# Softmax normalisation moved onto probabilities on GpSimd; attention output produced already transposed by column-tiled P·V matmuls

A Trainium2 kernel in raw Bass, reviewed for correctness before it was run.

## The reference

~~~python
import numpy as np
import jax
import jax.numpy as jnp
def _softmax(x, axis=-1):
    return jax.nn.softmax(x, axis=axis)
def _gelu(x):
    return jax.nn.gelu(x, approximate=True)
def _silu(x):
    return jax.nn.silu(x)
def _sigmoid(x):
    return jax.nn.sigmoid(x)
def _layernorm(x, axis=-1, eps=1e-05):
    m = jnp.mean(x, axis=axis, keepdims=True)
    v = jnp.var(x, axis=axis, keepdims=True)
    return (x - m) / jnp.sqrt(v + eps)
def _scatter_add(tgt, idx, src, axis=0):
    return tgt.at[idx].add(src)
def _segment_sum(src, seg, n):
    return jax.ops.segment_sum(src, seg, n)
kernel_name = 'mk_xattn_seq_d1_seqx_r4_87768b'
def setup_inputs(seed: int=0):
    np.random.seed(seed)
    _w = jnp.asarray
    def _rec_inputs():
        import jax
        import jax.numpy as jnp
        _rk = jax.random.key(seed)
        x = -0.0003929 + 0.9999 * jax.random.normal(jax.random.fold_in(_rk, 1), (8, 112, 512), jnp.float32)
        _lenS = 112 - jax.random.randint(jax.random.fold_in(_rk, 7), (8,), 0, max(1, 112 // 4) + 1, jnp.int32)
        _lenS2 = 375 - jax.random.randint(jax.random.fold_in(_rk, 8), (8,), 0, max(1, 375 // 4) + 1, jnp.int32)
        _ctx_2048P = jax.random.normal(jax.random.fold_in(_rk, 11), (8, 16, 512), jnp.float32)
        _ctx_2048c = jax.random.dirichlet(jax.random.fold_in(_rk, 511), 0.3 * jnp.ones((16,), jnp.float32), (8, 375))
        _ctx_2048t = jnp.einsum('bsk,bkd->bsd', _ctx_2048c, _ctx_2048P)
        _ctx_2048t = _ctx_2048t * jax.lax.rsqrt(jnp.mean(jnp.square(_ctx_2048t)) + 1e-12) * 0.953939
        ctx_2048 = -8.57375e-05 + 0.999917 * (_ctx_2048t + 0.3 * jax.random.normal(jax.random.fold_in(_rk, 611), (8, 375, 512), jnp.float32))
        _validS = jnp.arange(112)[None, :] < _lenS[:, None]
        _validS2 = jnp.arange(375)[None, :] < _lenS2[:, None]
        _causal = jnp.tril(jnp.ones((112, 112), dtype=bool))
        mask_BxS2_bf1 = jnp.ones((8, 375), dtype=bool)
        return (x, ctx_2048, mask_BxS2_bf1)
    x, ctx_2048, mask_BxS2_bf1 = _rec_inputs()
    def _L0_xattn_setup():
        import jax, jax.numpy as jnp
        import numpy as np
        HIDDEN = 512
        HEADS = 16
        HEAD_DIM = HIDDEN // HEADS
        LN_EPS = 1e-05
        GATE_INIT = 0.5
        def _layer_norm(x, gamma, beta):
            mu = jnp.mean(x, axis=-1, keepdims=True)
            var = jnp.mean(jnp.square(x - mu), axis=-1, keepdims=True)
            return (x - mu) * jax.lax.rsqrt(var + LN_EPS) * gamma + beta
        key = jax.random.key(seed)
        ks = jax.random.split(key, 8)
        B, T_TEXT, T_AUDIO = (4, 512, 375)
        s = 0.02
        return {'hidden_states': jax.random.normal(ks[0], (B, T_TEXT, HIDDEN), jnp.float32), 'audio_kv': jax.random.normal(ks[1], (B, T_AUDIO, HIDDEN), jnp.float32), 'audio_attention_mask': jnp.ones((B, T_AUDIO), dtype=bool), 'Wq': jax.random.normal(ks[2], (HIDDEN, HIDDEN), jnp.float32) * s, 'Wk': jax.random.normal(ks[3], (HIDDEN, HIDDEN), jnp.float32) * s, 'Wv': jax.random.normal(ks[4], (HIDDEN, HIDDEN), jnp.float32) * s, 'Wo': jax.random.normal(ks[5], (HIDDEN, HIDDEN), jnp.float32) * s, 'ln_gamma': jnp.ones((HIDDEN,), jnp.float32), 'ln_beta': jnp.zeros((HIDDEN,), jnp.float32), 'gate': jnp.array([GATE_INIT], jnp.float32)}
    _L0_xattn_all = _L0_xattn_setup()
    _L0_xattn_in = {k: v for k, v in _L0_xattn_all.items() if k in ('Wq', 'Wk', 'Wv', 'Wo', 'ln_gamma', 'ln_beta', 'gate')}
    del _L0_xattn_all
    return {'x': x, 'ctx_2048': ctx_2048, 'mask_BxS2_bf1': mask_BxS2_bf1, 'L0_xattn_Wq': _L0_xattn_in['Wq'], 'L0_xattn_Wk': _L0_xattn_in['Wk'], 'L0_xattn_Wv': _L0_xattn_in['Wv'], 'L0_xattn_Wo': _L0_xattn_in['Wo'], 'L0_xattn_ln_gamma': _L0_xattn_in['ln_gamma'], 'L0_xattn_ln_beta': _L0_xattn_in['ln_beta'], 'L0_xattn_gate': _L0_xattn_in['gate']}
def reference(x, ctx_2048, mask_BxS2_bf1, L0_xattn_Wq, L0_xattn_Wk, L0_xattn_Wv, L0_xattn_Wo, L0_xattn_ln_gamma, L0_xattn_ln_beta, L0_xattn_gate):
    import jax
    import jax.numpy as jnp
    def _L0_xattn_ref(hidden_states, audio_kv, audio_attention_mask, Wq, Wk, Wv, Wo, ln_gamma, ln_beta, gate):
        import jax, jax.numpy as jnp
        import numpy as np
        HIDDEN = 512
        HEADS = 16
        HEAD_DIM = HIDDEN // HEADS
        LN_EPS = 1e-05
        GATE_INIT = 0.5
        def _layer_norm(x, gamma, beta):
            mu = jnp.mean(x, axis=-1, keepdims=True)
            var = jnp.mean(jnp.square(x - mu), axis=-1, keepdims=True)
            return (x - mu) * jax.lax.rsqrt(var + LN_EPS) * gamma + beta
        B, Tt, D = hidden_states.shape
        Ta = audio_kv.shape[1]
        scale = HEAD_DIM ** (-0.5)
        a = _layer_norm(audio_kv, ln_gamma, ln_beta)
        Q = (hidden_states @ Wq.T).reshape(B, Tt, HEADS, HEAD_DIM).transpose(0, 2, 1, 3)
        K = (a @ Wk.T).reshape(B, Ta, HEADS, HEAD_DIM).transpose(0, 2, 1, 3)
        V = (a @ Wv.T).reshape(B, Ta, HEADS, HEAD_DIM).transpose(0, 2, 1, 3)
        scores = jnp.einsum('bhtd,bhsd->bhts', Q, K) * scale
        mask = audio_attention_mask[:, None, None, :]
        scores = jnp.where(mask, scores, jnp.float32(-jnp.inf))
        attn = jax.nn.softmax(scores, axis=-1)
        out = jnp.einsum('bhts,bhsd->bhtd', attn, V)
        out = out.transpose(0, 2, 1, 3).reshape(B, Tt, D)
        out = out @ Wo.T
        return hidden_states + jnp.tanh(gate) * out
    x = _L0_xattn_ref(x, ctx_2048, mask_BxS2_bf1, L0_xattn_Wq, L0_xattn_Wk, L0_xattn_Wv, L0_xattn_Wo, L0_xattn_ln_gamma, L0_xattn_ln_beta, L0_xattn_gate)
    return x
_drawn_inputs = setup_inputs
def setup_inputs(seed=0):
    import zlib
    import numpy as np
    out = dict(_drawn_inputs(seed))
    spreads = {'L0_xattn_ln_gamma': (1.0, 0.6), 'L0_xattn_ln_beta': (0.0, 0.8)}
    factors = {'L0_xattn_Wq': 8.0, 'L0_xattn_Wk': 8.0}
    for name, (base, spread) in spreads.items():
        noise = np.random.default_rng([zlib.crc32(name.encode()), seed]).standard_normal(out[name].shape)
        drawn = base * np.exp(spread * noise) if base else spread * noise
        out[name] = jnp.asarray(drawn.astype(out[name].dtype))
    for name, factor in factors.items():
        out[name] = (out[name] * factor).astype(out[name].dtype)
    return out
~~~

## The kernel before

This version passed the check below.

Parts that the change does not touch are left out, as marked.

~~~python
from contextlib import ExitStack
import concourse.bass as bass
from concourse import mybir
F32 = mybir.dt.float32
F32R = mybir.dt.float32r
U8 = mybir.dt.uint8
ALU = mybir.AluOpType
ACT = mybir.ActivationFunctionType
AX = mybir.AxisListType
HEADS = 16
PER_QUAD = 4
EPS = 1e-5
MASKED = 2.0 ** 127 * 1.5
LEAST_MAX = -(2.0 ** 126)
DMA = 16
def build(nc, x, xT, ctx_in, mask4, wqT, wkT, wvT, woT, gamma, beta, gate, masks_dram, out):
    B, T, D = x.shape
    S = ctx_in.shape[1]
    C = 3
    P = S // C
    KB = D // 128
    HD = D // HEADS
    Q = HEADS // PER_QUAD
    SCALE = float(HD) ** -0.5
    LOOPS = (B - 4) // 2
    PACKED = 3 * HD + 1
    SE = S + S % 2
    assert P * C == S and Q == KB and PER_QUAD * HD == 128 and B % 2 == 0 and B >= 6 and PER_QUAD * HD + C * T <= 512
    with ExitStack() as stack:
        def sb(name, shape, dt=F32):
            return stack.enter_context(nc.sbuf_tensor(name, shape, dt))
        def sem(name):
            return stack.enter_context(nc.semaphore(name))
        ident = sb("ident", [128, 128])
        raw = sb("raw", [128, 2, KB, D])
        wk_hi, wk_lo = sb("wk_hi", [128, KB, D], F32R), sb("wk_lo", [128, KB, D], F32R)
# ... lines 37 to 43 left out
        bias_k = sb("bias_k", [128, Q])
        bias_v = sb("bias_v", [128, Q])
        z = sb("z", [P, C, D])
        stats = sb("stats", [P, C, 6])
# ... lines 48 to 61 left out
        z_first = v[:, 1, :, :]
        probs = sb("probs", [128, 2, PER_QUAD, S])
        probs_t = sb("probs_t", [P, PER_QUAD, C, T])
        row_max = sb("row_max", [T, 2, PER_QUAD])
        nbias = sb("nbias", [T, 2, PER_QUAD])
        row_sum = sb("row_sum", [T, 2, PER_QUAD])
        row_inv = sb("row_inv", [T, 2, PER_QUAD])
        o_sb = sb("o_sb", [T, 2, 128])
        ot_hi = sb("ot_hi", [128, 2, Q, T], F32R)
        ot_lo = sb("ot_lo", [128, 2, Q, T], F32R)
        rows = sb("rows", [T, D])
        mask_u8 = rows[0:B, :].bitcast(U8)[:, 0:PER_QUAD * S]
        ps_s = stack.enter_context(nc.psum_tensor("ps_s", [128, PER_QUAD, 512], F32))
        ps_t = stack.enter_context(nc.psum_tensor("ps_t", [128, 2, 512], F32))
        ps = stack.enter_context(nc.psum_tensor("ps", [128, 2, 512], F32))
        SPARE = 512 - PER_QUAD * HD
        ps_o = ps_t[0:T, 0, SPARE:512]
        ps_ot = ps_t[:, 1, SPARE:SPARE + T]
        ctx_loaded, xt_loaded, x_loaded = sem("ctx_loaded"), sem("xt_loaded"), sem("x_loaded")
        ctx1_loaded = sem("ctx1_loaded")
        small_loaded, mask_loaded = sem("small_loaded"), sem("mask_loaded")
        raw_loaded = [sem(f"raw_loaded{i}") for i in range(2)]
        mask_stored = sem("mask_stored")
        k_packed = [sem(f"k_packed{q}") for q in range(Q)]
        q_packed = [sem(f"q_packed{q}") for q in range(Q)]
        out_stored = sem("out_stored")
        z_done, k_done, v_done, q_done = sem("z_done"), sem("k_done"), sem("v_done"), sem("q_done")
        bias_done, s_done, t_done = sem("bias_done"), sem("s_done"), sem("t_done")
        o_done, ot_done, y_done = sem("o_done"), sem("ot_done"), sem("y_done")
        zh_ready, kh_ready, qh_ready, oh_ready = sem("zh_ready"), sem("kh_ready"), sem("qh_ready"), sem("oh_ready")
        v_ready, exp_ready, pt_ready, gate_ready = sem("v_ready"), sem("exp_ready"), sem("pt_ready"), sem("gate_ready")
        wh_ready, xh0_ready = sem("wh_ready"), sem("xh0_ready")
        zl_ready, kl_ready, ql_ready, ol_ready = sem("zl_ready"), sem("kl_ready"), sem("ql_ready"), sem("ol_ready")
        y_ready, on_ready, max_ready, nbias_ready = sem("y_ready"), sem("on_ready"), sem("max_ready"), sem("nbias_ready")
        inv_ready, stats_ready, mv_ready, ln_stats = sem("inv_ready"), sem("stats_ready"), sem("mv_ready"), sem("ln_stats")
        bias_ready, wl_ready, mask_ready = sem("bias_ready"), sem("wl_ready"), sem("mask_ready")
        xl0_ready = sem("xl0_ready")
        ident_zero, ident_ready, consts_ready = sem("ident_zero"), sem("ident_ready"), sem("consts_ready")
        var_ready, rstd_ready, z_ready = sem("var_ready"), sem("rstd_ready"), sem("z_ready")
        xh_ready, xl_ready = sem("xh_ready"), sem("xl_ready")
        def fixed(eng, value):
            return value if isinstance(value, int) else eng.to_reg(value)
        def odd_slot(j):
            return 2 * j + 1
        def even_slot(j):
            return 2 * j + 2
        block = stack.enter_context(nc.Block())
        @block.sync
        def _(sp):
# ... lines 111 to 120 left out
            def pack_k(q, b):
# ... lines 122 to 124 left out
                sp.dma_start(kp[3 * HD:3 * HD + 1, PER_QUAD * q:PER_QUAD * (q + 1), 0:S].bitcast(F32),
                             masks_dram[b].rearrange("(o g s) -> o g s", o=1, g=PER_QUAD)).then_inc(k_packed[q], DMA)
            def next_q(b, q, par_next, pair_next):
                count = fixed(sp, 4 * b + q + 1)
                sp.wait_ge(mask_stored, DMA)
                sp.wait_ge(s_done, count)
                count = fixed(sp, 4 * pair_next + q + 1)
                sp.wait_ge(mask_stored, DMA)
                sp.wait_ge(ql_ready, count)
                pack_q(q, par_next)
            def next_k(b, q):
                count = fixed(sp, 4 * (b - 1) + q + 1)
                sp.wait_ge(mask_stored, DMA)
                sp.wait_ge(s_done, count)
                count = fixed(sp, 4 * b + q + 1)
                sp.wait_ge(mask_stored, DMA)
                sp.wait_ge(kl_ready, count)
                pack_k(q, b)
            def slot(b, par_next, pair_next, first=False, last=False, xt_pair=None, load_ahead=True):
                if not first:
                    next_k(b, 3)
# ... lines 146 to 148 left out
                if xt_pair is not None:
                    count = fixed(sp, xt_pair - 1)
                    sp.wait_ge(mask_stored, DMA)
                    sp.wait_ge(xl_ready, count)
                    load_xt(xt_pair)
                if not last:
                    next_q(b, 0, par_next, pair_next)
                if not first:
                    count = fixed(sp, b)
                    sp.wait_ge(mask_stored, DMA)
                    sp.wait_ge(y_ready, count)
                    sp.dma_start(out[b - 1], rows[:, :]).then_inc(out_stored, DMA)
                if not last:
# ... lines 162 to 164 left out
                if not first:
                    count = fixed(sp, DMA * b)
                    sp.wait_ge(mask_stored, DMA)
                    sp.wait_ge(out_stored, count)
                sp.dma_start(rows[:, :], x[b]).then_inc(x_loaded, DMA)
                if not last:
                    next_k(b + 1, 1)
                    next_q(b, 3, par_next, pair_next)
                    if load_ahead:
                        count = fixed(sp, 4 * (b + 3))
                        sp.wait_ge(mask_stored, DMA)
                        sp.wait_ge(z_done, count)
                        load_ctx(b + 3)
                    next_k(b + 1, 2)
# ... lines 179 to 184 left out
            sp.wait_ge(mask_ready, 1)
            sp.dma_start(masks_dram, probs[0:B, 0, :, :].rearrange("b g s -> b (g s)")).then_inc(mask_stored, DMA)
            sp.wait_ge(wl_ready, KB)
            load_weight(0, wvT)
# ... lines 189 to 212 left out
            slot(B - 1, 0, 0, last=True)
            sp.wait_ge(y_ready, B)
            sp.dma_start(out[B - 1], rows[:, :]).then_inc(out_stored, DMA)
            sp.wait_ge(out_stored, DMA * B)
        @block.tensor
        def _(pe):
# ... lines 219 to 222 left out
            def project_k(q, par, bank, ks=range(KB)):
# ... lines 224 to 227 left out
                if ks[-1] == KB - 1:
                    mm.then_inc(k_done, 1)
            def project_v(c, par, bank, ks=range(KB)):
                for k in ks:
# ... lines 232 to 234 left out
                if ks[-1] == KB - 1:
                    mm.then_inc(v_done, 1)
            def project_q(q, bank, ks=range(KB)):
                for k in ks:
# ... lines 239 to 241 left out
                if ks[-1] == KB - 1:
                    mm.then_inc(q_done, 1)
            def project_out(par, bank, ks=range(KB)):
                for k in ks:
                    mm = part3(ps[0:T, bank, 0:D], (ot_hi[:, par, k, :], ot_lo[:, par, k, :]),
                               (wo_hi[:, k, :], wo_lo[:, k, :]), k == 0, k == KB - 1)
                if ks[-1] == KB - 1:
                    mm.then_inc(y_done, 1)
            def transpose_z(k, dst, src=z):
                for c in range(C):
                    mm = nc.tensor.transpose(dst[:, P * c:P * (c + 1)], src[:, c, 128 * k:128 * (k + 1)],
                                             ident[0:P, 0:P])
                mm.then_inc(z_done, 1)
            def sum_bias(i):
                for q in range(Q):
                    for k in range(KB):
                        mm = nc.tensor.matmul(ps_t[:, i, q:q + 1], raw[:, i, k, 128 * q:128 * (q + 1)],
                                              bet[:, k:k + 1], start=(k == 0), stop=(k == KB - 1))
                mm.then_inc(bias_done, 1)
            def scores(b, q, first=False):
                pe.wait_ge(k_packed[q], 4 * DMA * (b + 1))
                pe.wait_ge(q_packed[q], 3 * DMA * (b + 1))
                for g in range(PER_QUAD):
                    if not first:
                        pe.wait_ge(exp_ready, 4 * (4 * b + q - 1) + g + 1)
                    h = PER_QUAD * q + g
                    mm = nc.tensor.matmul(ps_s[0:T, g, 0:SE], qp[0:PACKED, h, :], kp[0:PACKED, h, :],
                                          start=True, stop=True)
                mm.then_inc(s_done, 1)
            def transpose_p(n, par, g):
                for c in range(C):
                    mm = nc.tensor.transpose(ps_t[0:P, g % 2, T * c:T * (c + 1)],
                                             probs[0:T, par, g, P * c:P * (c + 1)], ident[0:T, 0:T])
                mm.then_inc(t_done, 1)
            def transpose_first(n, par, first=False):
                pe.wait_ge(exp_ready, 4 * n + 1)
                if not first:
                    pe.wait_ge(pt_ready, 4 * n - 1)
                    pe.wait_ge(on_ready, n)
                transpose_p(n, par, 0)
                pe.wait_ge(exp_ready, 4 * n + 2)
                if not first:
                    pe.wait_ge(pt_ready, 4 * n)
                    pe.wait_ge(ol_ready, n)
                transpose_p(n, par, 1)
            def transpose_second(n, par):
                pe.wait_ge(exp_ready, 4 * n + 3)
                pe.wait_ge(pt_ready, 4 * n + 1)
                transpose_p(n, par, 2)
                pe.wait_ge(exp_ready, 4 * n + 4)
                pe.wait_ge(pt_ready, 4 * n + 2)
                transpose_p(n, par, 3)
            def times_v(b, q, par):
                n = 4 * b + q
                pe.wait_ge(pt_ready, 4 * n + 3)
                for g in range(PER_QUAD):
                    if g == PER_QUAD - 1:
                        pe.wait_ge(pt_ready, 4 * n + 4)
                    h = PER_QUAD * q + g
                    for c in range(C):
                        mm = nc.tensor.matmul(ps_o[:, HD * g:HD * (g + 1)], probs_t[:, g, c, :],
                                              v[:, par, c, HD * h:HD * (h + 1)], start=(c == 0), stop=(c == C - 1))
                mm.then_inc(o_done, 1)
            def transpose_o(n, par):
                pe.wait_ge(on_ready, n + 1)
                nc.tensor.transpose(ps_ot, o_sb[:, par, :], ident[0:T, 0:T]).then_inc(ot_done, 1)
            def slot(b, par, first=False, last=False, with_z=True):
                with_q = par == 1 and not last
                with_z = with_z and not last
                other = 0 if with_z else 1
                n = 4 * b
                scores(b, 0, first)
                if first:
                    pe.wait_ge(bias_ready, 2)
                else:
                    transpose_first(n - 1, 1)
                pe.wait_ge(kl_ready, 4 * b + 3)
                project_v(1, par, 0, [0])
                if not first:
                    transpose_second(n - 1, 1)
                project_v(1, par, 0, [1, 2, 3])
                if not first:
                    times_v(b - 1, 3, 1 - par)
                pe.wait_ge(v_ready, 3 * b + 1)
                project_v(2, par, 1, [0, 1])
                if not first:
                    transpose_o(n - 1, 1)
                project_v(2, par, 1, [2, 3])
                pe.wait_ge(v_ready, 3 * b + 2)
                project_k(3, par, 0)
                scores(b, 1)
                transpose_first(n, 0, first)
                if with_z:
# ... lines 335 to 338 left out
                if not first:
                    pe.wait_ge(ol_ready, n)
                    if with_z:
                        pe.wait_ge(kl_ready, 4 * b + 4)
                    else:
                        pe.wait_ge(v_ready, 3 * b + 3)
                    project_out(1 - par, other, [0, 1])
                pe.wait_ge(v_ready, 3 * b + 3)
                times_v(b, 0, par)
                if not first:
                    project_out(1 - par, other, [2, 3])
                if with_z:
                    pe.wait_ge(zl_ready, 4 * (b + 2) + 1)
                    transpose_z(1, ps[:, 1, :])
                transpose_o(n, 0)
                if with_q:
                    pe.wait_ge(xl_ready, xt_count(b))
                    pe.wait_ge(y_ready, b)
                    project_q(0, 0)
                    pe.wait_ge(zl_ready, 4 * (b + 2) + 2)
                    project_q(1, 1)
                scores(b, 2)
                transpose_first(n + 1, 1)
                if not last:
                    if with_q:
                        pe.wait_ge(ql_ready, q_count(b) + 1)
                    elif with_z and not first:
                        pe.wait_ge(y_ready, b)
                    else:
                        pe.wait_ge(kl_ready, 4 * b + 4)
                    project_k(0, 1 - par, 0, [0])
# ... lines 370 to 372 left out
                times_v(b, 1, par)
                if with_q:
                    pe.wait_ge(ql_ready, q_count(b) + 2)
                    project_q(2, 1)
# ... lines 377 to 379 left out
                if not last:
                    if with_z:
                        pe.wait_ge(kl_ready, 4 * (b + 1) + 1)
                    else:
                        pe.wait_ge(y_ready, b)
                    project_k(1, 1 - par, other, [0])
                transpose_o(n + 1, 1)
                if not last:
                    project_k(1, 1 - par, other, [1, 2, 3])
                scores(b, 3)
                transpose_first(n + 2, 0)
                if with_q:
                    if with_z:
                        pe.wait_ge(ql_ready, q_count(b) + 3)
# ... lines 394 to 398 left out
                if with_q:
                    pe.wait_ge(kl_ready, 4 * (b + 1) + 2)
                    project_q(3, 0)
                    times_v(b, 2, par)
                    if with_z:
                        pe.wait_ge(zl_ready, 4 * (b + 2) + 3)
                        transpose_z(3, ps[:, 1, :])
                    pe.wait_ge(ql_ready, q_count(b) + 4)
                    project_k(2, 1 - par, 0, [0])
                    transpose_o(n + 2, 0)
                    project_k(2, 1 - par, 0, [1, 2, 3])
                    pe.wait_ge(zl_ready, 4 * (b + 2) + 4)
                    project_v(0, 1 - par, 1)
                elif not last:
                    if with_z:
                        pe.wait_ge(kl_ready, 4 * (b + 1) + 2)
                    else:
                        pe.wait_ge(kl_ready, 4 * (b + 1) + 1)
                    project_k(2, 1 - par, 0)
                    times_v(b, 2, par)
                    if with_z:
                        pe.wait_ge(zl_ready, 4 * (b + 2) + 4)
                    else:
                        pe.wait_ge(kl_ready, 4 * (b + 1) + 2)
                    project_v(0, 1 - par, 1, [0])
                    transpose_o(n + 2, 0)
                    project_v(0, 1 - par, 1, [1, 2, 3])
                else:
                    times_v(b, 2, par)
                    transpose_o(n + 2, 0)
            def q_count(b):
                return 2 * (b + 1)
            pe.wait_ge(xl0_ready, 1)
            for k in range(KB):
                pe.wait_ge(wl_ready, k + 1)
                project_q(0, 0, [k])
            pe.wait_ge(ident_ready, 1)
            pe.wait_ge(consts_ready, 4)
            pe.wait_ge(z_ready, 1)
            transpose_z(0, ps_s[:, 0, :])
# ... lines 439 to 467 left out
            pe.wait_ge(zl_ready, 8)
            slot(0, 0, first=True)
            pe.wait_ge(wl_ready, 4 * KB)
            with pe.Fori(0, LOOPS) as j:
                xt_count = lambda b: j + 1
                slot(odd_slot(j), 1)
                slot(even_slot(j), 0)
            xt_count = lambda b: (b - 1) // 2 + 1
            slot(B - 3, 1)
            slot(B - 2, 0, with_z=False)
            slot(B - 1, 1, last=True)
            n = 4 * B - 1
            transpose_first(n, 1)
            pe.wait_ge(kl_ready, 4 * B)
            project_out(1, 0, [0, 1])
            transpose_second(n, 1)
            project_out(1, 0, [2])
            times_v(B - 1, 3, 1)
            transpose_o(n, 1)
            pe.wait_ge(ol_ready, n + 1)
            project_out(1, 0, [3])
        @block.scalar
        def _(act):
            def high(dst, src, done, count, ready, bias=0.0):
                act.wait_ge(done, count)
                nc.scalar.activation(dst, src, ACT.Identity, bias=bias).then_inc(ready, 1)
            def high_z(b, par, k, src):
                high(zt_hi[:, par, k, 0:S], src[:, 0:S], z_done, 4 * b + k + 1, zh_ready)
            def high_k(b, q, bank, before):
                if before is not None:
                    act.wait_ge(k_packed[before[1]], 4 * DMA * (before[0] + 1))
                high(k_hi[:, q % 2, :], ps[:, bank, 0:S], k_done, 4 * b + q + 1, kh_ready, bias_k[:, q:q + 1])
            def high_q(base, q, bank):
                high(q_hi[:, q, :], ps[:, bank, 0:2 * T], q_done, base + q + 1, qh_ready)
            def next_q(b, q, bank):
                act.wait_ge(q_packed[q], 3 * DMA * (b + 1))
                high_q(2 * (b + 1), q, bank)
            def high_o(n, par, q):
                high(ot_hi[:, par, q, :], ps_ot, ot_done, n + 1, oh_ready, bias_v[:, q:q + 1])
            def copy_v(b, par, c, bank):
                act.wait_ge(v_done, 3 * b + c + 1)
                nc.scalar.activation(v[:, par, c, :], ps[0:P, bank, 0:D], ACT.Copy).then_inc(v_ready, 1)
            def exps(n, par, heads):
                for g in heads:
                    if g == 0:
                        act.wait_ge(nbias_ready, n + 1)
                    nc.scalar.activation(probs[0:T, par, g, :], ps_s[0:T, g, 0:S], ACT.Exp,
                                         bias=nbias[:, par, g:g + 1], scale=SCALE,
                                         accum_out=row_sum[:, par, g:g + 1]).then_inc(exp_ready, 1)
            def copy_pt(n, heads):
                for g in heads:
                    act.wait_ge(t_done, 4 * n + g + 1)
                    nc.scalar.activation(probs_t[:, g, :, :].rearrange("p c t -> p (c t)"),
                                         ps_t[0:P, g % 2, 0:C * T], ACT.Copy).then_inc(pt_ready, 1)
            def slot(b, par, first=False, last=False, with_z=True):
                n = 4 * b
                with_q = par == 1 and not last
# ... lines 525 to 620 left out
            high_o(n, 1, 3)
        @block.vector
        def _(dve):
            def low(dst, hi, src, high_ready, count, ready, bias=0.0):
                dve.wait_ge(high_ready, count)
                nc.vector.scalar_tensor_tensor(dst, src, bias, hi.bitcast(F32), ALU.add,
                                               ALU.subtract).then_inc(ready, 1)
            def low_z(b, par, k, src):
                low(zt_lo[:, par, k, 0:S], zt_hi[:, par, k, 0:S], src[:, 0:S], zh_ready, 4 * b + k + 1, zl_ready)
            def low_k(b, q, bank):
                low(k_lo[:, q % 2, :], k_hi[:, q % 2, :], ps[:, bank, 0:S], kh_ready, 4 * b + q + 1, kl_ready,
                    bias_k[:, q:q + 1])
            def low_q(base, q, bank):
                low(q_lo[:, q, :], q_hi[:, q, :], ps[:, bank, 0:2 * T], qh_ready, base + q + 1, ql_ready)
            def low_o(n, par, q):
                low(ot_lo[:, par, q, :], ot_hi[:, par, q, :], ps_ot, oh_ready, n + 1, ol_ready, bias_v[:, q:q + 1])
            def maxima(n, par):
                dve.wait_ge(s_done, n + 1)
                nc.vector.tensor_reduce(row_max[:, par, :], ps_s[0:T, :, 0:S], AX.X, ALU.max).then_inc(max_ready, 1)
                dve.wait_ge(max_ready, n + 1)
                nc.vector.tensor_scalar(nbias[:, par, :], row_max[:, par, :], LEAST_MAX, -SCALE, ALU.max,
                                        ALU.mult).then_inc(nbias_ready, 1)
            def inverses(n, par):
                dve.wait_ge(exp_ready, 4 * n + 4)
                nc.vector.reciprocal(row_inv[:, par, :], row_sum[:, par, :]).then_inc(inv_ready, 1)
            def normalise_o(n, par):
                dve.wait_ge(inv_ready, n + 1)
                dve.wait_ge(o_done, n + 1)
                nc.vector.tensor_tensor(o_sb[:, par, :].rearrange("t (g d) -> t g d", g=PER_QUAD),
                                        ps_o.rearrange("t (g d) -> t g d", g=PER_QUAD),
                                        row_inv[:, par, :].unsqueeze(2).to_broadcast([T, PER_QUAD, HD]),
                                        ALU.mult).then_inc(on_ready, 1)
            def ln_statistics(b, src=z):
                for c in range(C):
                    nc.vector.bn_stats(stats[:, c, :], src[:, c, :]).then_inc(stats_ready, 1)
                count = fixed(dve, C * (b + 1))
                dve.wait_ge(ctx_loaded, DMA)
                dve.wait_ge(stats_ready, count)
                for c in range(C):
                    nc.vector.bn_aggr(mv[:, c, :], stats[:, c, :]).then_inc(mv_ready, 1)
                dve.wait_ge(mv_ready, C * (b + 1))
                nc.vector.tensor_scalar(neg_mean[:, :], mv[:, :, 0], -1.0, None, ALU.mult).then_inc(ln_stats, 1)
                nc.vector.tensor_scalar(var_eps[:, :], mv[:, :, 1], EPS, None, ALU.add).then_inc(ln_stats, 1)
            def residual(b, bank):
                dve.wait_ge(y_done, b + 1)
                dve.wait_ge(x_loaded, DMA * (b + 1))
                nc.vector.tensor_tensor(rows[:, :], ps[0:T, bank, 0:D], rows[:, :], ALU.add).then_inc(y_ready, 1)
            def slot(b, par, first=False, last=False, with_z=True):
                n = 4 * b
                with_q = par == 1 and not last
                with_z = with_z and not last
                base = 2 * (b + 1)
                if not first:
                    inverses(n - 1, 1)
                maxima(n, 0)
                if with_z:
                    if first:
                        dve.wait_ge(z_ready, 2)
                    dve.wait_ge(ctx_loaded, DMA * (b + 2))
                    ln_statistics(b + 2)
                if not first:
                    normalise_o(n - 1, 1)
                    low_o(n - 1, 1 - par, 3)
                low_k(b, 3, 0)
                inverses(n, 0)
                maxima(n + 1, 1)
                if with_z:
                    low_z(b + 2, par, 0, ps[:, 1, :])
                normalise_o(n, 0)
                if not first:
                    residual(b - 1, 0 if with_z else 1)
                if with_z:
                    low_z(b + 2, par, 1, ps[:, 1, :])
                low_o(n, par, 0)
                if with_q:
                    low_q(base, 0, 0)
                    low_q(base, 1, 1)
                inverses(n + 1, 1)
                maxima(n + 2, 0)
                if not last:
                    low_k(b + 1, 0, 0)
                normalise_o(n + 1, 1)
                if with_q:
                    low_q(base, 2, 1)
                elif with_z:
                    low_z(b + 2, par, 2, ps[:, 1, :])
                low_o(n + 1, par, 1)
                if not last:
                    low_k(b + 1, 1, 0 if with_z else 1)
                inverses(n + 2, 0)
                maxima(n + 3, 1)
                if with_q:
                    low_z(b + 2, par, 2, ps[:, 1, :])
                    low_q(base, 3, 0)
                elif with_z:
                    low_z(b + 2, par, 3, ps[:, 1, :])
                if with_q:
                    normalise_o(n + 2, 0)
                    low_z(b + 2, par, 3, ps[:, 1, :])
                    low_o(n + 2, par, 2)
                    low_k(b + 1, 2, 0)
                else:
                    if not last:
                        low_k(b + 1, 2, 0)
                    normalise_o(n + 2, 0)
                    low_o(n + 2, par, 2)
            def split_low(w_hi, w_lo, i, high_count, scale_of):
                for k in range(KB):
                    dve.wait_ge(wh_ready, high_count + k + 1)
                    nc.vector.scalar_tensor_tensor(w_lo[:, k, :], raw[:, i, k, :], scale_of(k),
                                                   w_hi[:, k, :].bitcast(F32), ALU.mult,
                                                   ALU.subtract).then_inc(wl_ready, 1)
            def copy_bias(dst, i, count):
                dve.wait_ge(bias_done, count)
                nc.vector.tensor_copy(dst[:, :], ps_t[:, i, 0:Q]).then_inc(bias_ready, 1)
            dve.wait_ge(mask_loaded, DMA)
            nc.vector.tensor_scalar(probs[0:B, 0, :, :].rearrange("b g s -> b (g s)"), mask_u8, -1.0, MASKED,
                                    ALU.add, ALU.mult).then_inc(mask_ready, 1)
            dve.wait_ge(ctx_loaded, DMA)
            ln_statistics(0)
            dve.wait_ge(xh0_ready, 1)
            nc.vector.tensor_tensor(xt_lo[:, :, :], xt[:, :, :], xt_hi[:, :, :].bitcast(F32),
                                    ALU.subtract).then_inc(xl0_ready, 1)
            split_low(wq_hi, wq_lo, 0, 0, lambda k: 1.0)
            for k in range(KB):
                low_z(0, 0, k, ps_s[:, k, :])
                if k % 2:
                    low_q(0, k // 2, k // 2)
            dve.wait_ge(small_loaded, 3 * DMA)
            split_low(wk_hi, wk_lo, 1, KB, lambda k: gam[:, k:k + 1])
            copy_bias(bias_k, 1, 1)
            low_q(0, 2, 0)
            low_q(0, 3, 1)
            dve.wait_ge(z_ready, 1)
            dve.wait_ge(ctx1_loaded, DMA)
            ln_statistics(1, z_first)
            dve.wait_ge(bias_ready, 1)
            low_k(0, 0, 0)
            low_k(0, 1, 1)
            for k in range(2):
                low_z(1, 1, k, ps_s[:, k, :])
            split_low(wv_hi, wv_lo, 0, 2 * KB, lambda k: gam[:, k:k + 1])
            low_k(0, 2, 0)
            for k in range(2, KB):
                low_z(1, 1, k, ps_s[:, k, :])
            copy_bias(bias_v, 0, 2)
            dve.wait_ge(gate_ready, 1)
            split_low(wo_hi, wo_lo, 1, 3 * KB, lambda k: gate_t[:, 0:1])
            dve.wait_ge(bias_ready, 2)
            slot(0, 0, first=True)
            with dve.Fori(0, LOOPS) as j:
                slot(odd_slot(j), 1)
                slot(even_slot(j), 0)
            slot(B - 3, 1)
            slot(B - 2, 0, with_z=False)
            slot(B - 1, 1, last=True)
            n = 4 * B - 1
            inverses(n, 1)
            normalise_o(n, 1)
            low_o(n, 1, 3)
            residual(B - 1, 0)
        @block.gpsimd
        def _(pool):
            def normalise(b, src=z):
                pool.wait_ge(ln_stats, 2 * (b + 1))
                nc.gpsimd.tensor_tensor(rstd[:, :], var_eps[:, :], minus_half[:, :], ALU.pow).then_inc(rstd_ready, 1)
                count = fixed(pool, b + 1)
                pool.wait_ge(consts_ready, 4)
                pool.wait_ge(rstd_ready, count)
                for c in range(C):
                    last = nc.gpsimd.tensor_scalar(src[:, c, :], src[:, c, :], neg_mean[:, c:c + 1], rstd[:, c:c + 1],
                                                   ALU.add, ALU.mult)
                last.then_inc(z_ready, 1)
            def split_xt(pair):
                pool.wait_ge(xt_loaded, DMA * (pair + 1))
                count = fixed(pool, 4 * pair)
                pool.wait_ge(consts_ready, 4)
                pool.wait_ge(q_done, count)
                nc.gpsimd.tensor_copy(xt_hi[:, :, :], xt[:, :, :]).then_inc(xh_ready, 1)
                pool.wait_ge(xh_ready, pair)
                nc.gpsimd.tensor_tensor(xt_lo[:, :, :], xt[:, :, :], xt_hi[:, :, :].bitcast(F32),
                                        ALU.subtract).then_inc(xl_ready, 1)
            nc.gpsimd.memset(minus_half[:, :], -0.5).then_inc(consts_ready, 1)
            pool.wait_ge(consts_ready, 1)
            nc.gpsimd.memset(qp[3 * HD:3 * HD + 1, :, :].bitcast(F32), 1.0).then_inc(consts_ready, 1)
            pool.wait_ge(consts_ready, 2)
            nc.gpsimd.memset(ident[:, :], 0.0).then_inc(ident_zero, 1)
            pool.wait_ge(ident_zero, 1)
            nc.gpsimd.affine_select(out=ident[:, :], in_=ident[:, :], compare_op=ALU.not_equal, fill=1.0, base=0,
                                    pattern=[[-1, 128]], channel_multiplier=1).then_inc(ident_ready, 1)
            nc.gpsimd.memset(zt_hi[:, :, :, S:SE].bitcast(F32), 0.0)
            nc.gpsimd.memset(zt_lo[:, :, :, S:SE].bitcast(F32), 0.0).then_inc(consts_ready, 1)
            nc.gpsimd.memset(kp[:, :, S:SE].bitcast(F32), 0.0).then_inc(consts_ready, 1)
            pool.wait_ge(ident_ready, 1)
            pool.wait_ge(consts_ready, 4)
            normalise(0)
            normalise(1, z_first)
            normalise(2)
            with pool.Fori(0, LOOPS) as j:
                split_xt(j + 1)
                normalise(odd_slot(j) + 2)
                normalise(even_slot(j) + 2)
            split_xt(LOOPS + 1)
            normalise(B - 1)
def kernel(x, ctx_2048, mask_BxS2_bf1, L0_xattn_Wq, L0_xattn_Wk, L0_xattn_Wv, L0_xattn_Wo, L0_xattn_ln_gamma,
           L0_xattn_ln_beta, L0_xattn_gate):
    import numpy as np
    import concourse.bacc as bacc
    from concourse.bass_utils import run_bass_kernel_spmd
    B, T, D = x.shape
    S = ctx_2048.shape[1]
    C, HD, KB = 3, D // HEADS, D // 128
    def heads_inner(w):
        return w.T.reshape(D, D // 128, PER_QUAD, HD).transpose(0, 1, 3, 2).reshape(D, D)
    mask = np.asarray(mask_BxS2_bf1).view(np.uint8).reshape(B, 1, S // C, C).transpose(0, 1, 3, 2)
    arrays = {
        "x": x,
        "xT": np.asarray(x).reshape(B // 2, 2 * T, D).transpose(0, 2, 1),
        "ctx_in": ctx_2048,
        "mask4": np.broadcast_to(mask, (B, PER_QUAD, C, S // C)).reshape(B, PER_QUAD * S),
        "wqT": heads_inner(np.asarray(L0_xattn_Wq)),
        "wkT": heads_inner(np.asarray(L0_xattn_Wk)),
# ... lines 843 to 850 left out
    aps = {k: nc.dram_tensor(k, a.shape, mybir.dt.from_np(a.dtype), kind="ExternalInput").ap()
           for k, a in arrays.items()}
    masks_dram = nc.dram_tensor("masks_dram", (B, PER_QUAD * S), F32, kind="Internal").ap()
    out = nc.dram_tensor("out", (B, T, D), F32, kind="ExternalOutput").ap()
# ... lines 855 to 858 left out
~~~

## The change

The change removes the per-quad normalise and output transpose from the attention loop. VectorE still forms the reciprocal row sums, but GpSimd now scales the exponentials in place before TensorE transposes them. Four 32-column matmul tiles then write each head's output, already transposed, to its own 32 partitions of `ps_o`, from which ScalarE and VectorE split it into `ot_hi` and `ot_lo`. This drops `o_sb`, `ps_ot`, `transpose_o` and `normalise_o`, and shortens the chain on TensorE and VectorE.

~~~diff
--- before.py
+++ after.py
@@ -24,9 +24,9 @@
     SCALE = float(HD) ** -0.5
     LOOPS = (B - 4) // 2
     PACKED = 3 * HD + 1
     SE = S + S % 2
-    assert P * C == S and Q == KB and PER_QUAD * HD == 128 and B % 2 == 0 and B >= 6 and PER_QUAD * HD + C * T <= 512
+    assert P * C == S and Q == KB and PER_QUAD * HD == 128 and B % 2 == 0 and B >= 6 and (C + 1) * T <= 512
     with ExitStack() as stack:
         def sb(name, shape, dt=F32):
             return stack.enter_context(nc.sbuf_tensor(name, shape, dt))
         def sem(name):
@@ -65,19 +65,16 @@
         row_max = sb("row_max", [T, 2, PER_QUAD])
         nbias = sb("nbias", [T, 2, PER_QUAD])
         row_sum = sb("row_sum", [T, 2, PER_QUAD])
         row_inv = sb("row_inv", [T, 2, PER_QUAD])
-        o_sb = sb("o_sb", [T, 2, 128])
         ot_hi = sb("ot_hi", [128, 2, Q, T], F32R)
         ot_lo = sb("ot_lo", [128, 2, Q, T], F32R)
         rows = sb("rows", [T, D])
         mask_u8 = rows[0:B, :].bitcast(U8)[:, 0:PER_QUAD * S]
         ps_s = stack.enter_context(nc.psum_tensor("ps_s", [128, PER_QUAD, 512], F32))
         ps_t = stack.enter_context(nc.psum_tensor("ps_t", [128, 2, 512], F32))
         ps = stack.enter_context(nc.psum_tensor("ps", [128, 2, 512], F32))
-        SPARE = 512 - PER_QUAD * HD
-        ps_o = ps_t[0:T, 0, SPARE:512]
-        ps_ot = ps_t[:, 1, SPARE:SPARE + T]
+        ps_o = ps_t[:, 0, C * T:C * T + T]
         ctx_loaded, xt_loaded, x_loaded = sem("ctx_loaded"), sem("xt_loaded"), sem("x_loaded")
         ctx1_loaded = sem("ctx1_loaded")
         small_loaded, mask_loaded = sem("small_loaded"), sem("mask_loaded")
         raw_loaded = [sem(f"raw_loaded{i}") for i in range(2)]
@@ -86,20 +83,20 @@
         q_packed = [sem(f"q_packed{q}") for q in range(Q)]
         out_stored = sem("out_stored")
         z_done, k_done, v_done, q_done = sem("z_done"), sem("k_done"), sem("v_done"), sem("q_done")
         bias_done, s_done, t_done = sem("bias_done"), sem("s_done"), sem("t_done")
-        o_done, ot_done, y_done = sem("o_done"), sem("ot_done"), sem("y_done")
+        o_done, y_done = sem("o_done"), sem("y_done")
         zh_ready, kh_ready, qh_ready, oh_ready = sem("zh_ready"), sem("kh_ready"), sem("qh_ready"), sem("oh_ready")
         v_ready, exp_ready, pt_ready, gate_ready = sem("v_ready"), sem("exp_ready"), sem("pt_ready"), sem("gate_ready")
         wh_ready, xh0_ready = sem("wh_ready"), sem("xh0_ready")
         zl_ready, kl_ready, ql_ready, ol_ready = sem("zl_ready"), sem("kl_ready"), sem("ql_ready"), sem("ol_ready")
-        y_ready, on_ready, max_ready, nbias_ready = sem("y_ready"), sem("on_ready"), sem("max_ready"), sem("nbias_ready")
+        y_ready, max_ready, nbias_ready = sem("y_ready"), sem("max_ready"), sem("nbias_ready")
         inv_ready, stats_ready, mv_ready, ln_stats = sem("inv_ready"), sem("stats_ready"), sem("mv_ready"), sem("ln_stats")
         bias_ready, wl_ready, mask_ready = sem("bias_ready"), sem("wl_ready"), sem("mask_ready")
         xl0_ready = sem("xl0_ready")
         ident_zero, ident_ready, consts_ready = sem("ident_zero"), sem("ident_ready"), sem("consts_ready")
         var_ready, rstd_ready, z_ready = sem("var_ready"), sem("rstd_ready"), sem("z_ready")
-        xh_ready, xl_ready = sem("xh_ready"), sem("xl_ready")
+        p_ready, xh_ready, xl_ready = sem("p_ready"), sem("xh_ready"), sem("xl_ready")
         def fixed(eng, value):
             return value if isinstance(value, int) else eng.to_reg(value)
         def odd_slot(j):
             return 2 * j + 1
@@ -273,39 +270,33 @@
                     mm = nc.tensor.transpose(ps_t[0:P, g % 2, T * c:T * (c + 1)],
                                              probs[0:T, par, g, P * c:P * (c + 1)], ident[0:T, 0:T])
                 mm.then_inc(t_done, 1)
             def transpose_first(n, par, first=False):
-                pe.wait_ge(exp_ready, 4 * n + 1)
+                pe.wait_ge(p_ready, 4 * n + 1)
                 if not first:
                     pe.wait_ge(pt_ready, 4 * n - 1)
-                    pe.wait_ge(on_ready, n)
+                    pe.wait_ge(ol_ready, n)
                 transpose_p(n, par, 0)
-                pe.wait_ge(exp_ready, 4 * n + 2)
+                pe.wait_ge(p_ready, 4 * n + 2)
                 if not first:
                     pe.wait_ge(pt_ready, 4 * n)
-                    pe.wait_ge(ol_ready, n)
                 transpose_p(n, par, 1)
             def transpose_second(n, par):
-                pe.wait_ge(exp_ready, 4 * n + 3)
+                pe.wait_ge(p_ready, 4 * n + 3)
                 pe.wait_ge(pt_ready, 4 * n + 1)
                 transpose_p(n, par, 2)
-                pe.wait_ge(exp_ready, 4 * n + 4)
+                pe.wait_ge(p_ready, 4 * n + 4)
                 pe.wait_ge(pt_ready, 4 * n + 2)
                 transpose_p(n, par, 3)
             def times_v(b, q, par):
                 n = 4 * b + q
-                pe.wait_ge(pt_ready, 4 * n + 3)
-                for g in range(PER_QUAD):
-                    if g == PER_QUAD - 1:
-                        pe.wait_ge(pt_ready, 4 * n + 4)
-                    h = PER_QUAD * q + g
-                    for c in range(C):
-                        mm = nc.tensor.matmul(ps_o[:, HD * g:HD * (g + 1)], probs_t[:, g, c, :],
-                                              v[:, par, c, HD * h:HD * (h + 1)], start=(c == 0), stop=(c == C - 1))
+                pe.wait_ge(pt_ready, 4 * n + 4)
+                for c in range(C):
+                    for g in range(PER_QUAD):
+                        h = PER_QUAD * q + g
+                        mm = nc.tensor.matmul(ps_o[HD * g:HD * (g + 1), :], v[:, par, c, HD * h:HD * (h + 1)],
+                                              probs_t[:, g, c, :], start=(c == 0), stop=(c == C - 1))
                 mm.then_inc(o_done, 1)
-            def transpose_o(n, par):
-                pe.wait_ge(on_ready, n + 1)
-                nc.tensor.transpose(ps_ot, o_sb[:, par, :], ident[0:T, 0:T]).then_inc(ot_done, 1)
             def slot(b, par, first=False, last=False, with_z=True):
                 with_q = par == 1 and not last
                 with_z = with_z and not last
                 other = 0 if with_z else 1
@@ -323,10 +314,8 @@
                 if not first:
                     times_v(b - 1, 3, 1 - par)
                 pe.wait_ge(v_ready, 3 * b + 1)
                 project_v(2, par, 1, [0, 1])
-                if not first:
-                    transpose_o(n - 1, 1)
                 project_v(2, par, 1, [2, 3])
                 pe.wait_ge(v_ready, 3 * b + 2)
                 project_k(3, par, 0)
                 scores(b, 1)
@@ -349,9 +338,8 @@
                     project_out(1 - par, other, [2, 3])
                 if with_z:
                     pe.wait_ge(zl_ready, 4 * (b + 2) + 1)
                     transpose_z(1, ps[:, 1, :])
-                transpose_o(n, 0)
                 if with_q:
                     pe.wait_ge(xl_ready, xt_count(b))
                     pe.wait_ge(y_ready, b)
                     project_q(0, 0)
@@ -382,9 +370,8 @@
                         pe.wait_ge(kl_ready, 4 * (b + 1) + 1)
                     else:
                         pe.wait_ge(y_ready, b)
                     project_k(1, 1 - par, other, [0])
-                transpose_o(n + 1, 1)
                 if not last:
                     project_k(1, 1 - par, other, [1, 2, 3])
                 scores(b, 3)
                 transpose_first(n + 2, 0)
@@ -404,9 +391,8 @@
                         pe.wait_ge(zl_ready, 4 * (b + 2) + 3)
                         transpose_z(3, ps[:, 1, :])
                     pe.wait_ge(ql_ready, q_count(b) + 4)
                     project_k(2, 1 - par, 0, [0])
-                    transpose_o(n + 2, 0)
                     project_k(2, 1 - par, 0, [1, 2, 3])
                     pe.wait_ge(zl_ready, 4 * (b + 2) + 4)
                     project_v(0, 1 - par, 1)
                 elif not last:
@@ -420,13 +406,11 @@
                         pe.wait_ge(zl_ready, 4 * (b + 2) + 4)
                     else:
                         pe.wait_ge(kl_ready, 4 * (b + 1) + 2)
                     project_v(0, 1 - par, 1, [0])
-                    transpose_o(n + 2, 0)
                     project_v(0, 1 - par, 1, [1, 2, 3])
                 else:
                     times_v(b, 2, par)
-                    transpose_o(n + 2, 0)
             def q_count(b):
                 return 2 * (b + 1)
             pe.wait_ge(xl0_ready, 1)
             for k in range(KB):
@@ -482,9 +466,8 @@
             project_out(1, 0, [0, 1])
             transpose_second(n, 1)
             project_out(1, 0, [2])
             times_v(B - 1, 3, 1)
-            transpose_o(n, 1)
             pe.wait_ge(ol_ready, n + 1)
             project_out(1, 0, [3])
         @block.scalar
         def _(act):
@@ -502,9 +485,9 @@
             def next_q(b, q, bank):
                 act.wait_ge(q_packed[q], 3 * DMA * (b + 1))
                 high_q(2 * (b + 1), q, bank)
             def high_o(n, par, q):
-                high(ot_hi[:, par, q, :], ps_ot, ot_done, n + 1, oh_ready, bias_v[:, q:q + 1])
+                high(ot_hi[:, par, q, :], ps_o, o_done, n + 1, oh_ready, bias_v[:, q:q + 1])
             def copy_v(b, par, c, bank):
                 act.wait_ge(v_done, 3 * b + c + 1)
                 nc.scalar.activation(v[:, par, c, :], ps[0:P, bank, 0:D], ACT.Copy).then_inc(v_ready, 1)
             def exps(n, par, heads):
@@ -632,9 +615,9 @@
                     bias_k[:, q:q + 1])
             def low_q(base, q, bank):
                 low(q_lo[:, q, :], q_hi[:, q, :], ps[:, bank, 0:2 * T], qh_ready, base + q + 1, ql_ready)
             def low_o(n, par, q):
-                low(ot_lo[:, par, q, :], ot_hi[:, par, q, :], ps_ot, oh_ready, n + 1, ol_ready, bias_v[:, q:q + 1])
+                low(ot_lo[:, par, q, :], ot_hi[:, par, q, :], ps_o, oh_ready, n + 1, ol_ready, bias_v[:, q:q + 1])
             def maxima(n, par):
                 dve.wait_ge(s_done, n + 1)
                 nc.vector.tensor_reduce(row_max[:, par, :], ps_s[0:T, :, 0:S], AX.X, ALU.max).then_inc(max_ready, 1)
                 dve.wait_ge(max_ready, n + 1)
@@ -642,15 +625,8 @@
                                         ALU.mult).then_inc(nbias_ready, 1)
             def inverses(n, par):
                 dve.wait_ge(exp_ready, 4 * n + 4)
                 nc.vector.reciprocal(row_inv[:, par, :], row_sum[:, par, :]).then_inc(inv_ready, 1)
-            def normalise_o(n, par):
-                dve.wait_ge(inv_ready, n + 1)
-                dve.wait_ge(o_done, n + 1)
-                nc.vector.tensor_tensor(o_sb[:, par, :].rearrange("t (g d) -> t g d", g=PER_QUAD),
-                                        ps_o.rearrange("t (g d) -> t g d", g=PER_QUAD),
-                                        row_inv[:, par, :].unsqueeze(2).to_broadcast([T, PER_QUAD, HD]),
-                                        ALU.mult).then_inc(on_ready, 1)
             def ln_statistics(b, src=z):
                 for c in range(C):
                     nc.vector.bn_stats(stats[:, c, :], src[:, c, :]).then_inc(stats_ready, 1)
                 count = fixed(dve, C * (b + 1))
@@ -669,62 +645,55 @@
                 n = 4 * b
                 with_q = par == 1 and not last
                 with_z = with_z and not last
                 base = 2 * (b + 1)
-                if not first:
-                    inverses(n - 1, 1)
                 maxima(n, 0)
                 if with_z:
                     if first:
                         dve.wait_ge(z_ready, 2)
                     dve.wait_ge(ctx_loaded, DMA * (b + 2))
                     ln_statistics(b + 2)
-                if not first:
-                    normalise_o(n - 1, 1)
+                inverses(n, 0)
+                if not first:
                     low_o(n - 1, 1 - par, 3)
                 low_k(b, 3, 0)
-                inverses(n, 0)
                 maxima(n + 1, 1)
                 if with_z:
                     low_z(b + 2, par, 0, ps[:, 1, :])
-                normalise_o(n, 0)
+                inverses(n + 1, 1)
                 if not first:
                     residual(b - 1, 0 if with_z else 1)
                 if with_z:
                     low_z(b + 2, par, 1, ps[:, 1, :])
                 low_o(n, par, 0)
                 if with_q:
                     low_q(base, 0, 0)
                     low_q(base, 1, 1)
-                inverses(n + 1, 1)
                 maxima(n + 2, 0)
                 if not last:
                     low_k(b + 1, 0, 0)
-                normalise_o(n + 1, 1)
+                inverses(n + 2, 0)
                 if with_q:
                     low_q(base, 2, 1)
                 elif with_z:
                     low_z(b + 2, par, 2, ps[:, 1, :])
                 low_o(n + 1, par, 1)
                 if not last:
                     low_k(b + 1, 1, 0 if with_z else 1)
-                inverses(n + 2, 0)
                 maxima(n + 3, 1)
                 if with_q:
                     low_z(b + 2, par, 2, ps[:, 1, :])
                     low_q(base, 3, 0)
                 elif with_z:
                     low_z(b + 2, par, 3, ps[:, 1, :])
-                if with_q:
-                    normalise_o(n + 2, 0)
+                if not with_q and not last:
+                    low_k(b + 1, 2, 0)
+                if with_q:
                     low_z(b + 2, par, 3, ps[:, 1, :])
-                    low_o(n + 2, par, 2)
+                inverses(n + 3, 1)
+                low_o(n + 2, par, 2)
+                if with_q:
                     low_k(b + 1, 2, 0)
-                else:
-                    if not last:
-                        low_k(b + 1, 2, 0)
-                    normalise_o(n + 2, 0)
-                    low_o(n + 2, par, 2)
             def split_low(w_hi, w_lo, i, high_count, scale_of):
                 for k in range(KB):
                     dve.wait_ge(wh_ready, high_count + k + 1)
                     nc.vector.scalar_tensor_tensor(w_lo[:, k, :], raw[:, i, k, :], scale_of(k),
@@ -774,10 +743,8 @@
             slot(B - 3, 1)
             slot(B - 2, 0, with_z=False)
             slot(B - 1, 1, last=True)
             n = 4 * B - 1
-            inverses(n, 1)
-            normalise_o(n, 1)
             low_o(n, 1, 3)
             residual(B - 1, 0)
         @block.gpsimd
         def _(pool):
@@ -799,8 +766,22 @@
                 nc.gpsimd.tensor_copy(xt_hi[:, :, :], xt[:, :, :]).then_inc(xh_ready, 1)
                 pool.wait_ge(xh_ready, pair)
                 nc.gpsimd.tensor_tensor(xt_lo[:, :, :], xt[:, :, :], xt_hi[:, :, :].bitcast(F32),
                                         ALU.subtract).then_inc(xl_ready, 1)
+            def normalise_probs(n, par):
+                count = fixed(pool, n + 1)
+                pool.wait_ge(consts_ready, 4)
+                pool.wait_ge(inv_ready, count)
+                for g in range(PER_QUAD):
+                    nc.gpsimd.tensor_scalar(probs[0:T, par, g, :], probs[0:T, par, g, :], row_inv[:, par, g:g + 1],
+                                            1.0, ALU.mult, ALU.mult).then_inc(p_ready, 1)
+            def slot(b, xt_pair=None, with_z=True):
+                if xt_pair is not None:
+                    split_xt(xt_pair)
+                if with_z:
+                    normalise(b + 2)
+                for q in range(Q):
+                    normalise_probs(4 * b + q, q % 2)
             nc.gpsimd.memset(minus_half[:, :], -0.5).then_inc(consts_ready, 1)
             pool.wait_ge(consts_ready, 1)
             nc.gpsimd.memset(qp[3 * HD:3 * HD + 1, :, :].bitcast(F32), 1.0).then_inc(consts_ready, 1)
             pool.wait_ge(consts_ready, 2)
@@ -814,15 +795,15 @@
             pool.wait_ge(ident_ready, 1)
             pool.wait_ge(consts_ready, 4)
             normalise(0)
             normalise(1, z_first)
-            normalise(2)
+            slot(0)
             with pool.Fori(0, LOOPS) as j:
-                split_xt(j + 1)
-                normalise(odd_slot(j) + 2)
-                normalise(even_slot(j) + 2)
-            split_xt(LOOPS + 1)
-            normalise(B - 1)
+                slot(odd_slot(j), j + 1)
+                slot(even_slot(j))
+            slot(B - 3, LOOPS + 1)
+            slot(B - 2, with_z=False)
+            slot(B - 1, with_z=False)
 def kernel(x, ctx_2048, mask_BxS2_bf1, L0_xattn_Wq, L0_xattn_Wk, L0_xattn_Wv, L0_xattn_Wo, L0_xattn_ln_gamma,
            L0_xattn_ln_beta, L0_xattn_gate):
     import numpy as np
     import concourse.bacc as bacc
~~~

## The check

The check is the build for the chip, then a run in the instruction-level simulator with its race detector on. The run must end, and the outputs must be finite and agree with the reference within bounds. The ways it can end:

A. it passes
B. a data race: two accesses to the same memory (SBUF, PSUM or DRAM) that nothing orders, a PSUM bank conflict among them
C. a semaphore race: a wait that different increments can meet, or an increment or clear that is not ordered with a wait and can change what the wait sees
D. deadlock or hang: instructions wait on each other for ever, whether the build finds the cycle, the simulator stops, or the run times out
E. NaN or inf turns up in an output or on the way
F. wrong values: finite, but they differ from the reference by more than the check allows
G. a read of memory that was never written or still holds another tile's data, or an access out of bounds
H. the build refuses the kernel: no space, an operand or instruction that the hardware rules do not allow, or a check of the builder such as low-precision accumulation
I. the chip stops the program with an error

## The review, before the run

**probs.** ScalarE writes `probs[par]` in `exps(n)`. VectorE waits `exp_ready, 4 * n + 4` and signals `inv_ready`. GpSimd waits for `n + 1`, scales each head in place and signals `p_ready`, and the transposes wait for `4 * n + 1` to `4 * n + 4`. Refill by `exps(n+2)` waits on `nbias_ready`, then `s_done`, then `scores(n+2)`, which follows the transposes of n in PE order. Ordered.

**row_sum, row_inv.** `inverses(n+2)` overwrites what GpSimd read for n. It waits on `exps(n+2)`, which by the same chain follows `p_ready` 4n+4. `exps(n+2)` refills `row_sum` only after `maxima(n+2)`, which VectorE issues after `inverses(n)`. Safe.

**ps_t bank 0.** Transposes of heads 0 and 2 use columns 0–335; `ps_o` uses 336–447, and (C+1)·T = 448. The head 0 transpose now waits `ol_ready, n`, so both readers of the previous `ps_o` are finished. It also waits `pt_ready, 4 * n - 1`, so head 2 of the previous quad has been copied. `times_v` waits `pt_ready, 4 * n + 4`, so no ScalarE read of the bank overlaps its writes. `low_o` waits for `oh_ready`. Bank 1 no longer holds `ps_ot`, so dropping the later `ol_ready` wait there is right.

**Accumulation.** The loops are now c outside and g inside, so four groups are open in one bank. Each covers its own partitions 32g to 32g+31, which is one quadrant. The Trainium skill's PSUM page says the start flag clears bank × written quadrants, so `start=(c == 0)` for g=1 leaves g=0's bits alone. Transposes into the bank come only before or after the group.

**Shapes.** The stationary operand is [125, 32], the moving one [125, 112], and the output [32, 112] at partition 0, 32, 64 or 96. These are legal column-tile starts in the skill's TensorE page. All operands appear to be fp32. Row 32g+d matches the old transposed layout, so `bias_v` and `wo` still fit.

**probs_t.** `copy_pt(n+1)` follows the transposes of n+1, which follow `times_v(n)` on PE.

**Counts.** GpSimd runs slot 0, slots 1–4 in two trips, then 5, 6, 7. That is 32 quads and 128 `p_ready` increments, matching the last wait of 4·31+4. `normalise` covers 0–7 and `split_xt` 1–3. Parity `q % 2` equals n % 2. `inv_ready` reaches 32: four per slot, with the tail call removed.

**Deadlock.** Only the `inverses` calls move among VectorE's remaining work.
- `inverses(n)` now precedes `low_o(n-1)` and `low_k(b, 3)`. Neither is needed by `scores(b, 0)` or by ScalarE work up to `scores(b, 1)`.
- `inverses(n+2)` and `inverses(n+3)` follow every low part that earlier PE work waits for.
- `inverses(n+1)` now precedes `residual(b-1)`. In odd slots `project_q(0, 0)` waits `y_ready, b`. A ScalarE order with `high_q(0)` ahead of the last `exps(n+1)` would close a cycle. That body is not shown, but `scores(b, 2)` needs those exponentials and they become ready much earlier.
- ScalarE could not already copy transposes before all exps of that quad, since `scores(n+1)` waits for all four heads before `transpose_first(n)`. The new all-head dependency is therefore not new inside the slots.
- GpSimd runs `split_xt` and `normalise(b + 2)` before the quads of b. Their inputs come from VectorE work ahead of `inverses(4b)`, from SP work independent of those quads, or from earlier `q_done`.

**Numerics.** (P/sum)·V replaces (P·V)/sum in fp32, and the V bias remains valid because rows sum to one. All 375 columns scaled were written by the exps.

The place deserving least trust is the moved `inverses(n + 1, 1)` against the unshown ScalarE order. Next is builder and simulator support for fp32 column tiles with interleaved groups.

A 75%, B 4%, C 2%, D 8%, E 1%, F 4%, G 1%, H 4%, I 1%.

Forecast: A

## The result

The version passed the check.

## Which parts matter

Each of these was run through the same check:

- the change without its part at lines 28 to 90 (from `assert P * C == S and Q == KB and PER_QUAD * HD == 128 and B % 2 == 0 `) of the kernel before: was refused by the build ("AssertionError: matmul output free dimension mismatch: expected 112 (rhs free dimension), but got 128 /   line 217, in build: @block.tensor /   line 456, in _: slot(0, 0, first=True)")

## Why

The run passed. The places below carry the most risk, and each is closed by printed code except the ScalarE order.

**Four open groups in one bank.** The new `times_v` runs c outside and g inside, so four accumulation groups are open in bank 0 of `ps_t` at once. Each writes `ps_o[HD * g:HD * (g + 1), :]`, which is partitions 32g to 32g+31, one whole quadrant. By the clearing rule the review cites, `start=(c == 0)` for g=1 clears the written bits in its own quadrant only. The same loop order on the old layout would lose data: there all four heads shared partitions 0–111 and differed only in columns. The start for g=1 would clear the bits of g=0, and g=0's c=1 product would overwrite instead of add (not run).

**Bank 0 between transposes and output.** The head 0 and head 2 transposes write columns 0–335, and `ps_o` takes 336–447. The new assertion covers this: (3 + 1)·112 = 448 ≤ 512.
- Into `times_v`: `pe.wait_ge(pt_ready, 4 * n + 4)` means ScalarE has finished copying all four heads.
- Out of it: `high_o` waits for `o_done`, `low_o` waits for `oh_ready`, and the next head 0 transpose waits on `pe.wait_ge(ol_ready, n)`.

That last wait used to stand before head 1, because `ps_ot` lay in bank 1. Left there, it would let the head 0 transposes write bank 0 while `low_o` still reads it. The columns are disjoint, but the bank is the same (not run).

**`probs` scaled in place.** The chain is exps, then `exp_ready` 4n+4, `inverses`, `inv_ready` n+1, GpSimd, `p_ready`, transposes. `times_v(n)` needs all four copies, so the transposes of quad n precede it, and in PE's order it precedes the scores of n+2. `exps(n+2)` waits for `nbias_ready`, hence for those scores. The same chain protects `row_inv[par]` and `row_sum[par]`. Had the transposes kept their `exp_ready` waits, they would have raced with GpSimd's writes (not run).

**Counts.** With B = 8, LOOPS is 2. GpSimd runs slot 0, slots 1–4 in two trips, then 5, 6 and 7. That is 32 quads and 128 increments of `p_ready`; the last wait is 4·31+4 = 128. VectorE calls `inverses` four times per slot, so `inv_ready` reaches 32.

**Order of `inverses`.** On VectorE, `inverses(n + 1, 1)` now stands before `residual(b - 1, ...)`. On PE, `scores(b, 1)` stands before `pe.wait_ge(y_ready, b)`, so the scores behind the awaited exponentials are issued before PE needs the residual. The cycle that the review names would need ScalarE to place the copy of the first Q projection ahead of those exps. The run ended, so no such cycle exists, though the ScalarE slot body is left out.

**Values.** Scaling before P·V is the same mathematics as scaling after it. Row 32g+d of `ps_o` matches the row order of the former transpose, so `bias_v[:, q:q + 1]` and `wo` still fit.

**What the partial run settles.** Without lines 28 to 90, the build refused the kernel because the old `ps_o` has 128 columns where 112 are expected. This shows that the new tile shape and the new matmul belong together. It tests neither the column offset nor any wait. No run isolates the moved `ol_ready` wait, the loop order or the new order of `inverses`.

## On a chip

The pass leaves open a chip run of fp32 matmuls in four column tiles with four groups open in one bank. The Trainium skill's page "PSUM — Partial Sum Buffer" supports it, reporting per-quadrant clearing as measured and different column tiles as allowed in one bank on disjoint partitions. Nothing shown ran this kernel on a chip, and no timing is shown.

## The review in hindsight

The forecast was right. The deciding steps were the quadrant argument ("Each covers its own partitions 32g to 32g+31, which is one quadrant") and the check of bank 0 by bank rather than by column, where the review saw that the head 0 transpose "now waits `ol_ready, n`, so both readers of the previous `ps_o` are finished".

The counts of 128 and 32 were worked out with the real trip numbers and hold. The remark that `scores(n+1)` already waits for all four heads' exponentials correctly shows that needing all four heads' exponentials is not new for the transposes inside the slots; the waits for the reciprocal and for GpSimd's scaling are new.

The review rightly marked the moved `inverses(n + 1, 1)` as the least certain place and named the ScalarE order that would have closed a cycle. That order could not be checked in the printed code, and the run settled it.

## What to carry to other kernels

When an accumulation loop is reordered so that several groups are open at once, check that no two share a PSUM bank and quadrant; disjoint columns are not enough if each group uses its own start flag. When a PSUM tile moves to another bank, check that every later access to that bank by another engine, reads included, is ordered after the tile's last reader, even where the columns do not overlap. When a step is inserted in place between a producer and a consumer, check that every consumer of the changed buffer waits on the new step's semaphore, then trace the refill of the buffer and of its scalars back through that step.
